# A change to a kernel

A Trainium2 kernel in raw Bass. Each change is traced through the code before it is run; then its result is given, and at the end why.

## The inputs

The reference program's inputs, by name, type and shape:

~~~text
x: float32 [100000, 32]
src: int32 [25000]
dst: int32 [25000]
edge_attr_16: float32 [25000, 16]
edge_weight: float32 [25000]
L0_gnn_kernel: float32 [16, 1024]
L0_gnn_bias: float32 [1024]
L1_gnn_W1: float32 [64, 32]
L1_gnn_b1: float32 [32]
L1_gnn_gamma1: float32 [32]
L1_gnn_beta1: float32 [32]
L1_gnn_W2: float32 [32, 32]
L1_gnn_b2: float32 [32]
L1_gnn_gamma2: float32 [32]
L1_gnn_beta2: float32 [32]
L3_gnn_beta: float32 [1]
L3_gnn_W1: float32 [32, 64]
L3_gnn_b1: float32 [64]
L3_gnn_W2: float32 [64, 32]
L3_gnn_b2: float32 [32]
~~~

## The kernel

This version passes the check below. Parts that the changes do not touch are left out, as marked.

~~~python
import concourse.bass as bass
from concourse import mybir
from contextlib import ExitStack
FP32 = mybir.dt.float32
I32 = mybir.dt.int32
F16 = mybir.dt.float16
BF16 = mybir.dt.bfloat16
ALU = mybir.AluOpType
ACT = mybir.ActivationFunctionType
AX = mybir.AxisListType
P = 128
D = 32
BOND = 16
# ... lines 14 to 19 left out
def gnn(nc, x, src, dst, attr, weight, bond_k, bond_b, w1a, b1a, g1a, be1a, w1b, b1b, g1b, be1b,
        beta3, w3a, b3a, w3b, b3b, out):
    NODES = x.shape[0]
    EDGES = src.shape[0]
    TILES = -(-EDGES // (P * 4)) * 4
    SLOTS = P * TILES
    QUADS = TILES // 4
    FULL_P = EDGES // TILES
    REST = EDGES - FULL_P * TILES
# ... lines 29 to 36 left out
    W_AT, DST_AT, X_AT = BOND, BOND + 1, BOND + 2
    ROW = X_AT + D
# ... lines 39 to 42 left out
    XROWS = 71
# ... lines 44 to 49 left out
    CHUNK = 28
    NC = TILES // CHUNK
    QUADS_C = CHUNK // 4
# ... lines 53 to 59 left out
    with ctx:
# ... lines 61 to 64 left out
        def sem(name):
            return ctx.enter_context(nc.semaphore(name))
# ... lines 67 to 69 left out
        edge_rows = dram("edge_rows", (SLOTS, ROW))
# ... lines 71 to 75 left out
        h_table = dram("h_table", (SLOTS, D))
# ... lines 77 to 81 left out
        wide_a, wide_b, wide_c = buf_ab[:, 0], buf_ab[:, 1], sb("wide_c", [P, TILES + 2, D])
        buf_a, buf_b, buf_c = (w[:, 0:TILES, :] for w in (wide_a, wide_b, wide_c))
# ... lines 84 to 86 left out
        x_live = spare[:, 0:TILES * D].rearrange("p (t d) -> p t d", d=D)
        packed = buf_ab[:, :, :, :].rearrange("p a t d -> p (a t d)")[:, 0:TILES * ROW].rearrange(
# ... lines 89 to 93 left out
        cnt, tot, run, turned_last = (early2[:, n * 896:n * 896 + w] for n, w in
                                      enumerate((LOS, LOS, LOS, 7 * P)))
# ... lines 96 to 119 left out
        src_raw = sb("src_raw", [P, TILES], I32)
# ... lines 121 to 132 left out
        live_in = live_words[:, TILES * 4:TILES * 8 + 8].rearrange("p (t k) -> p t k", k=4)
        LAST_AT, SLOT_AT, WEIGHT_AT, TAIL_AT = range(4)
# ... lines 135 to 156 left out
        mean = sb("mean", [P, TILES])
        var = sb("var", [P, TILES])
# ... lines 159 to 178 left out
        sums = sb("sums", [P, 2, D])
        bn_mean = sb("bn_mean", [P, D])
# ... lines 181 to 183 left out
        x_ring = [sb("x_ring0", [P, XROWS * D]),
                  buf_ab[:, :, :, :].rearrange("p a t d -> p (a t d)")[:, TILES * ROW:TILES * ROW + XROWS * D]]
        ps_t = [pb(f"ps_t{n}", [P, 4, P]) for n in range(2)]
        ps_u = [pb(f"ps_u{n}", [P, 2, BOND * D]) for n in range(2)]
        ps_o = [pb(f"ps_o{n}", [P, 4, P]) for n in range(2)]
        prod = x_ring[0][:, 0:2 * BOND * D].rearrange("p (t f) -> p t f", t=2)
        PART_W = CHUNK * KP // 2
        norm_parts = [wide_b.rearrange("p t d -> p (t d)")[:, n * PART_W:(n + 1) * PART_W].bitcast(BF16)
                      .rearrange("p (t n j) -> p t n j", n=PARTS, j=D) for n in range(2)]
        parts_t = [w_t[n][:, :, :].rearrange("p a b -> p (a b)").bitcast(BF16)[0:KP, :] for n in range(2)]
# ... lines 194 to 200 stand in the diff
            moves += level < ID_BITS
            crossing = max(0, level - (SORT_C.bit_length() - 1))
            if crossing:
# ... lines 204 to 209 left out
        weight_loads = [(bn_par[:, n, :], p.partition_broadcast(P)) for n, p in enumerate((g1a, be1a, g1b, be1b))]
        weight_loads.append((beta_c[:, :], beta3.partition_broadcast(P)))
        for t in range(4):
            r = slice(32 * t, 32 * t + 32)
# ... lines 214 to 218 left out
        weight_loads += [(bias_par[:, n, :], p.partition_broadcast(P)) for n, p in enumerate((b1a, b1b))]
        for n in range(PARTS):
            r = slice(D * n, D * n + D)
            weight_loads += [(bond_in[r, :], bond_k), (bias_in[r, :], bond_b)]
        for t in range(2):
            r = slice(H2 * t, H2 * t + H2)
# ... lines 225 to 232 left out
        rows_stored = sem("rows_stored")
        weights_in = sem("weights_in")
        blocks_blank = sem("blocks_blank")
        dve_step = sem("dve_step")
        bond_step = sem("bond_step")
        to_pe = sem("to_pe")
        from_pe = sem("from_pe")
# ... lines 240 to 249 left out
        x_padded = sem("x_padded")
        padded_stored = [sem(f"padded_stored{n}") for n in range(2)]
        got_rows = sem("got_rows")
# ... lines 253 to 259 stand in the diff
        state_kept = sem("state_kept")
        zeros_made = sem("zeros_made")
        zeros_stored = sem("zeros_stored")
# ... lines 263 to 265 left out
        blanks_made = sem("blanks_made")
        blanks_stored = sem("blanks_stored")
        live_put = sem("live_put")
# ... lines 269 to 275 stand in the diff
        y_made = sem("y_made")
        y_put = sem("y_put")
        y3_back = sem("y3_back")
        centred = sem("centred")
        squared = sem("squared")
# ... lines 281 to 291 left out
        lin_used = sem("lin_used")
# ... lines 293 to 299 left out
        x_added = sem("x_added")
        x_stored = [sem(f"x_stored{n}") for n in range(2)]
        out_rows = sem("out_rows")
# ... lines 303 to 309 stand in the diff
                for q in range(QUADS + 1):
                    if q < QUADS:
                        first(q, q % 2)
                    if q:
                        second(q - 1, (q - 1) % 2)
                return
            with eng.Fori(0, LOOPS) as i:
                for j in range(LOOP + 1):
                    if j < LOOP:
                        first(i * LOOP + j, j % 2)
                    if j:
                        second(i * LOOP + j - 1, (j - 1) % 2)
            first(QUADS - 1, (QUADS - 1) % 2)
            second(QUADS - 1, (QUADS - 1) % 2)
        def no_second(q, s):
# ... lines 325 to 329 left out
            with eng.Else():
                layers(TILES)
        def quad(buf, q):
# ... lines 333 to 340 stand in the diff
        @block.sync
        def _(sp):
            def by_edge(to, of):
                full = FULL_P * TILES
                yield sp.dma_start(to[0:FULL_P, 0:TILES], of[0:full].rearrange("(p t) k -> p t k", t=TILES))
                yield sp.dma_start(to[FULL_P:P, 0:REST], of[full:EDGES].unsqueeze(0))
            sp.wait_ge(keys_blank, 1)
            for to in (src_raw, key_i):
# ... lines 349 to 370 left out
                .then_inc(last_stored, 16)
            sp.wait_ge(last_stored, 32)
            full = P * XCH * XROWS
# ... lines 374 to 381 stand in the diff
            sp.dma_start(live_table[0:SLOTS].rearrange("(p t) k -> p t k", p=P), live_in[:, 0:TILES])\
                .then_inc(blanks_stored, 16)
            sp.dma_start(live_table[SLOTS:SLOTS + 2].unsqueeze(0), live_in[0:1, 0:2]).then_inc(blanks_stored, 16)
            sp.wait_ge(zeros_made, 1)
            for table in (y2_table, y3_table):
                for n in range(4):
                    sp.dma_start(table.rearrange("(p t) d -> p (t d)", p=P)[:, n * ZEROS:(n + 1) * ZEROS],
                                 x_ring[0][:, 0:ZEROS]).then_inc(zeros_stored, 16)
            sp.wait_ge(input_ready, NC)
            sp.dma_start(by_slot(h_table), buf_a).then_inc(h_stored, 16)
            sp.wait_ge(count_known, 1)
            def layers(vw):
# ... lines 394 to 397 left out
                for to, of in ((live_in[:, 0:1], before[:, 0:1]), (live_in[:, 1:1 + vw], here),
                               (live_in[0:P - 1, vw + 1:vw + 2], after[:, 0:1]),
                               (live_in[P - 1:P, vw + 1:vw + 2], live_table[last + 1:last + 2].unsqueeze(0))):
# ... lines 401 to 403 left out
                sp.wait_ge(h_put, 16 * vw)
                sp.dma_start(buf_b, by_slot(h_table)).then_inc(h_back, 16)
                sp.wait_ge(state_made, 2)
                sp.dma_start(by_slot(x2_table), x_state).then_inc(state_stored, 16)
                sp.wait_ge(h_put, 16 * vw * 2)
                sp.dma_start(buf_a, by_slot(h_table)).then_inc(h_back, 16)
# ... lines 410 to 416 stand in the diff
                sp.dma_start(buf_a, by_slot(h_table)).then_inc(h_back, 16)
                sp.wait_ge(y3_back, 16)
            narrow_or_wide(sp, layers)
        @block.scalar
        def _(act):
# ... lines 422 to 426 left out
            def load(c):
                if c >= 2:
                    act.wait_ge(x_stored[c % 2], 16 * (c // 2))
                act.dma_start(x_ring[c % 2][:, :], x_rows(x, c)).then_inc(x_loaded[c % 2], 16)
# ... lines 431 to 440 left out
            left = x_ring[XCH % 2][0:XLEFT, 0:D]
            load(0)
            act.wait_ge(last_back, 32)
            for c in range(XCH):
                if c + 1 < XCH:
                    load(c + 1)
                pad(c, x_ring[c % 2][:, :].rearrange("p (r d) -> p r d", d=D),
                    last_sb[:, c * XROWS:(c + 1) * XROWS], x_pad[c % 2], padded_rows[c])
                act.wait_ge(x_added, c + 1)
                act.dma_start(x_rows(out, c), x_ring[c % 2][:, :]).then_inc(x_stored[c % 2], 16)
# ... lines 451 to 456 left out
            normed = [0]
            def square(part):
                act.wait_ge(centred, normed[0] + part + 1)
                of = act_parts[part]
                act.activation(of[2], of[1], ACT.Square).then_inc(squared, 1)
            def root(part):
                act.wait_ge(root_ready, normed[0] + part + 1)
                v = act_parts[part][4]
                act.activation(v, v, ACT.Sqrt, bias=eps_c[:, :], scale=1.0 / D).then_inc(rooted, 1)
            def norm(parts):
                act_parts[:] = parts
                for n in range(len(parts) + 1):
                    if n < len(parts):
                        square(n)
# ... lines 471 to 476 stand in the diff
                    act.wait_ge(centred, normed[0] + n + 1)
                    act.activation(buf_b[:, a:b], buf_c[:, a:b], ACT.Square).then_inc(squared, 1)
                act.wait_ge(root_ready, normed[0] + NC)
                act.activation(bn_scale[:, :], bn_scale[:, :], ACT.Sqrt, bias=eps_c[:, :], scale=1.0 / EDGES)\
                    .then_inc(rooted, NC)
                normed[0] += NC
            def copy_turned(stage, blocks):
                def copy(q, s):
                    act.wait_ge(turned, stage * QUADS + q + 1)
                    act.wait_ge(lin_mm, stage * QUADS + q + 1)
# ... lines 487 to 489 left out
            def hidden(q, s):
                act.wait_ge(hid_mm, q + 1)
                act.wait_ge(lin_mm, 3 * QUADS + q + 1)
# ... lines 493 to 498 left out
            act_parts[:] = NORM0
            def first_parts(n):
                a, b = CHUNKS[n]
                act.wait_ge(input_ready, n + 1)
                if n >= 2:
                    act.wait_ge(turned, QUADS_C * (n - 1))
                act.activation(norm_parts[n % 2][:, :, 0], buf_a[:, a:b], ACT.Copy).then_inc(parts_first, 1)
            def second_parts(n):
                a, b = CHUNKS[n]
                act.wait_ge(rest_made, n + 1)
                act.activation(norm_parts[n % 2][:, :, 1], buf_c[:, a:b], ACT.Copy).then_inc(parts_second, 1)
# ... lines 510 to 513 left out
            for n in range(NC + 1):
                stages = [square, root, first_parts, second_parts] if n < NC else [None] * 4
                for stage, ahead in zip(stages + [None], ((), (1, 2), (3,), (4,), (5, 6, 7))):
                    for j in ahead:
                        q = QUADS_C * (n - 1) + j
                        if 0 <= q < QUADS and (n or j == QUADS_C):
                            copy_parts(q, q % 2)
                    if stage:
                        stage(n)
            normed[0] += NC
            act.wait_ge(count_known, 1)
            def relu_chunk(n, to):
                a, b = CHUNKS[n]
                relus[0] += 1
                act.wait_ge(scaled, relus[0])
                act.activation(to[:, a:b], buf_c[:, a:b], ACT.Relu).then_inc(relu_done, 1)
            relus = [0]
            def layers(vw):
# ... lines 532 to 538 stand in the diff
                relu_chunk(0, buf_a)
                for n in range(NC):
                    if n + 1 < NC:
                        relu_chunk(n + 1, buf_a)
                    for q in range(QUADS_C * n, QUADS_C * n + QUADS_C):
                        copy(q, q % 2)
# ... lines 545 to 552 stand in the diff
                first_then_second(act, copy_turned(3, 1), hidden)
                normed[0], relus[0] = NC, 0
            narrow_or_wide(act, layers)
        @block.gpsimd
        def _(gp):
# ... lines 558 to 579 left out
            def gather(to, table, rows_at, signal):
                gp.indirect_dma_start(out=to, out_offset=None, in_=table,
                                      in_offset=bass.IndirectOffsetOnAxis(ap=rows_at, axis=0),
                                      bounds_check=table.shape[0] - 1,
                                      oob_is_err=False).then_inc(signal, 16)
            def scatter(table, rows_at, of, signal):
                gp.indirect_dma_start(out=table, in_=of, in_offset=None,
                                      out_offset=bass.IndirectOffsetOnAxis(ap=rows_at, axis=0),
                                      bounds_check=table.shape[0] - 1, oob_is_err=False).then_inc(signal, 16)
# ... lines 589 to 596 stand in the diff
            gp.wait_ge(dst_known, 1)
            for n in range(2):
                gp.wait_ge(padded_stored[n], 16 * ((XCH + 2 - n) // 2))
            for t in range(TILES):
                gather(x_dst_rows[:, t, :], nodes_x, dst_index[:, t:t + 1], got_dst[t // CHUNK])
            gp.wait_ge(blanks_stored, 32)
            gp.wait_ge(rows_listed, 1)
            for t in range(TILES):
                scatter(live_table, live_index[:, t:t + 1], live_rows[:, t, :], live_put)
            gp.wait_ge(h_stored, 16)
            gp.wait_ge(zeros_stored, 16 * 8)
            gp.wait_ge(count_known, 1)
            def layers(vw):
                gathers, puts_h, puts_y = [0], [0], [0]
                def live_word(j, at):
# ... lines 612 to 623 stand in the diff
                    gp.wait_ge(y_made, puts_y[0])
                    for j in range(vw):
                        scatter(table, live_y[:, j:j + 1], wide_b[:, j, :], y_put)
                    gp.wait_ge(y_put, 16 * vw * puts_y[0])
# ... lines 628 to 630 left out
                at_live(x_live, x1_table)
                put_h()
                gp.wait_ge(state_stored, 16 * 2)
                at_live(x_live, x2_table)
                put_h()
                gp.wait_ge(state_stored, 16 * 3)
                at_live(wide_b, y1_table)
                gp.wait_ge(y_listed, 1)
                put_y(y2_table)
                at_live(wide_b, y2_table)
                put_y(y3_table)
                at_live(wide_b, y3_table)
# ... lines 643 to 645 left out
                for t in range(TILES):
                    if t % 4 == 0:
                        gp.wait_ge(lin_used, 3 * QUADS + t // 4 + 3)
                    scatter(out, tail_index[:, t:t + 1], x_state[:, t, :], out_rows)
# ... lines 650 to 652 left out
        def _(v):
            steps = [0]
            def step(ins):
                steps[0] += 1
                ins.then_inc(dve_step, 1)
            def settle():
                v.wait_ge(dve_step, steps[0])
            def link(ins):
                step(ins)
                settle()
# ... lines 663 to 667 left out
            def over_t(a, n):
                return a.unsqueeze(1).to_broadcast([P, n, D])
            step(v.memset(key_i[:, :], NODES))
            step(v.memset(src_raw[:, :], NODES))
            settle()
# ... lines 673 to 676 left out
            step(v.memset(packed, 0.0))
            settle()
# ... lines 679 to 685 left out
            settle()
            v.sem_inc(blocks_blank, 1)
            v.sem_inc(bond_step, STEPS)
            v.sem_inc(lin_used, 2)
# ... lines 690 to 697 left out
            settle()
# ... lines 699 to 714 left out
            step(v.tensor_copy(packed[:, :, 0:BOND], attr_in))
            step(v.tensor_copy(packed[:, :, W_AT], key_prev[:, :]))
            step(v.tensor_copy(packed[:, :, DST_AT], dst_index[:, :]))
            settle()
# ... lines 719 to 799 left out
            for h in range(2):
                step(v.tensor_copy(cnt[:, h * LO_H:(h + 1) * LO_H], ps_o[h][:, :, :].rearrange(
                    "p a b -> p (a b)")[:, 0:LO_H]))
            settle()
            pe_does()
            for h in range(2):
                part = slice(h * LO_H, (h + 1) * LO_H)
                step(v.tensor_copy(tot[:, part], ps_u[1][:, h, 0:LO_H]))
            settle()
            link(v.tensor_tensor_scan(run, ones_wide, tot, -1.0, op0=ALU.mult, op1=ALU.add))
            link(v.tensor_tensor(run, run, tot, ALU.subtract))
            for h in range(2):
                part = slice(h * LO_H, (h + 1) * LO_H)
                step(v.tensor_tensor(run[:, part], run[:, part], ps_u[0][:, h, 0:LO_H], ALU.add))
            step(v.tensor_scalar(cnt, cnt, 0.0, float(NOWHERE), ALU.is_equal, ALU.mult))
            settle()
# ... lines 816 to 820 left out
            settle()
# ... lines 822 to 827 left out
            for c in range(XCH):
                v.wait_ge(x_padded, 2 * c + 2)
                ring = x_ring[c % 2][:, :].rearrange("p (r d) -> p r d", d=D)
                link(v.tensor_tensor(ring, ring, over_t(idle_row[:, :], XROWS), ALU.add))
                v.sem_inc(x_added, 1)
            v.wait_ge(x_padded, 2 * XCH + 2)
            left = x_ring[XCH % 2][0:XLEFT, 0:D]
# ... lines 835 to 838 left out
            link(v.memset(x_ring[0][:, 0:ZEROS], 0.0))
# ... lines 840 to 847 left out
            step(v.memset(live_in, NOWHERE))
            step(v.tensor_copy(mean[:, :], slot_id[:, :]))
            settle()
            step(v.memset(live_in[:, :, WEIGHT_AT], 0))
            step(v.tensor_copy(live_rows[:, :, SLOT_AT], slot_id[:, :]))
            step(v.tensor_tensor(mean[:, :], mean[:, :], is_tail[:, :], ALU.mult))
            settle()
            v.sem_inc(blanks_made, 1)
            link(v.tensor_tensor_scan(own_tail[:, ::-1], not_tail[:, ::-1], mean[:, ::-1], 0.0,
# ... lines 857 to 862 left out
            step(v.tensor_reduce(out=bn_mean[:, 0:1], in_=from_prev[:, :], op=ALU.add, axis=AX.X))
            settle()
            link(v.tensor_tensor(own_tail[:, :], from_next[:, :], live[:, :], ALU.mult))
            step(v.tensor_reduce(out=bn_mean[:, 1:2], in_=own_tail[:, :], op=ALU.add, axis=AX.X))
            settle()
            link(v.tensor_tensor(bn_mean[:, 0:1], bn_mean[:, 0:1], bn_mean[:, 1:2], ALU.max))
            link(v.tensor_scalar(counts[:, 1:2], bn_mean[:, 0:1], float(RUN), None, ALU.is_gt))
# ... lines 870 to 872 left out
            step(v.tensor_copy(live_rows.bitcast(FP32)[:, :, WEIGHT_AT], rows[:, :, W_AT]))
            settle()
            v.sem_inc(dst_known, 1)
            normed = [0]
            def centre(parts, n):
                of, to, _, m, _ = parts[n]
                link(v.tensor_reduce(out=m, in_=of, op=ALU.add, axis=AX.X))
                link(v.tensor_scalar(m, m, 1.0 / D, None, ALU.mult))
                link(v.tensor_tensor(to, of, bcast(m, D), ALU.subtract))
                v.sem_inc(centred, 1)
            def spread(parts, n):
                v.wait_ge(squared, normed[0] + n + 1)
                link(v.tensor_reduce(out=parts[n][4], in_=parts[n][2], op=ALU.add, axis=AX.X))
                v.sem_inc(root_ready, 1)
            def scale(parts, n):
                _, to, _, _, var_n = parts[n]
                v.wait_ge(rooted, normed[0] + n + 1)
                link(v.reciprocal(var_n, var_n))
                link(v.scalar_tensor_tensor(to, to, 0.0, bcast(var_n, D), ALU.max, ALU.mult))
            def layer_norm(parts):
                for n in range(len(parts) + 2):
                    if n < len(parts):
                        centre(parts, n)
                    if 1 <= n <= len(parts):
                        spread(parts, n - 1)
# ... lines 898 to 917 stand in the diff
                normed[0] += NC
                link(v.reciprocal(bn_scale[:, :], bn_scale[:, :]))
                link(v.tensor_tensor(bn_scale[:, :], bn_scale[:, :], bn_par[:, 2 * n, :], ALU.mult))
            def batch_apply(n, chunk):
                a, b = CHUNKS[chunk]
# ... lines 923 to 930 stand in the diff
                    v.tensor_tensor(buf_c[:, bass.ds(q * 4, 4), :], ps_o[s][:, 0, :].rearrange(
                        "p (t d) -> p t d", d=D), over_t(bias_par[:, stage - 1, :], 4), ALU.add)\
                        .then_inc(lin_used, 1)
                return move
            def add_carry(buf, came, ops, cols):
                if cols.stop - cols.start > RUN:
                    for d in range(D):
                        step(v.scalar_tensor_tensor(buf[:, cols, d], came[:, cols], carry[:, d:d + 1],
                                                    buf[:, cols, d], ops[0], ops[1]))
                    settle()
                else:
                    part = x_ring[0][:, 0:RUN * D].rearrange("p (t d) -> p t d", d=D)
                    link(v.tensor_tensor(part, over_t(carry[:, :], RUN), bcast(came[:, cols], D), ops[0]))
                    link(v.tensor_tensor(buf[:, cols], buf[:, cols], part, ops[1]))
            def group_prefix(buf, run, of=None, largest=False, live_sums=False):
# ... lines 946 to 950 left out
                on = on[:, 0:buf.shape[1]]
                of = buf if of is None else of
                for d in range(D):
                    step(v.tensor_tensor_scan(buf[:, :, d], on, of[:, :, d], start, op0=ops[0], op1=ops[1]))
                step(v.memset(carry_t[:, 0:1], start))
                settle()
# ... lines 957 to 961 left out
                add_carry(buf, came, ops, slice(0, run))
            def tails_back(to, of, run):
                link(v.tensor_tensor(to[:, :, :], of[:, :, :], bcast(is_tail[:, :], D), ALU.mult))
# ... lines 965 to 967 left out
                settle()
                carry_back()
                add_carry(to, from_next, (ALU.mult, ALU.add), slice(TILES - run, TILES))
            def bond_quad(q, s):
                for h in range(2):
# ... lines 973 to 975 left out
                    v.tensor_tensor(prod[:, :, :].rearrange("p t (k i) -> p t k i", k=BOND),
                                    ps_u[h][:, :, :].rearrange("p t (k i) -> p t k i", k=BOND),
                                    bcast(rows[:, bass.ds(t, 2), 0:BOND], D), ALU.mult).then_inc(bond_step, 1)
                    v.wait_ge(bond_step, done + 1)
                    v.tensor_reduce(out=buf_c[:, bass.ds(t, 2), :],
                                    in_=prod[:, :, :].rearrange("p t (k i) -> p t i k", k=BOND),
                                    op=ALU.add, axis=AX.X).then_inc(bond_step, 1)
                    v.wait_ge(bond_step, done + 2)
                v.wait_ge(lin_mm, q + 3)
                v.tensor_tensor(quad(buf_c, q), quad(buf_c, q), ps_o[s][:, 0, :], ALU.add)\
# ... lines 986 to 988 left out
            for n in range(PARTS):
                step(v.tensor_copy(bond_parts[:, n:n + 1, :], w))
                step(v.tensor_copy(bias_parts[:, n:n + 1, :], b))
                settle()
                if n + 1 < PARTS:
                    step(v.tensor_tensor(w, w, bond_parts[:, n:n + 1, :], ALU.subtract))
                    step(v.tensor_tensor(b, b, bias_parts[:, n:n + 1, :], ALU.subtract))
                    settle()
            v.wait_ge(zeros_stored, 16 * 8)
            def rest(n):
                a, b = CHUNKS[n]
                v.wait_ge(parts_first, n + 1)
                link(v.tensor_tensor(buf_c[:, a:b], buf_a[:, a:b], norm_parts[n % 2][:, :, 0], ALU.subtract))
                v.sem_inc(rest_made, 1)
            def third_parts(n):
                a, b = CHUNKS[n]
                v.wait_ge(parts_second, n + 1)
                link(v.tensor_tensor(norm_parts[n % 2][:, :, 2], buf_c[:, a:b], norm_parts[n % 2][:, :, 1],
                                     ALU.subtract))
                v.sem_inc(parts_made, 1)
            def scale_first(n):
                scale(NORM0, n)
                v.sem_inc(input_ready, 1)
            def list_live():
                step(v.tensor_copy(live_rows[:, :, LAST_AT], x_dst_rows[:, :, D]))
                step(v.tensor_scalar(own_tail[:, :], x_dst_rows[:, :, D], float(SLOTS), None, ALU.is_lt))
                settle()
# ... lines 1016 to 1019 left out
                link(v.tensor_tensor(bn_mean[:, 0:1], ps_rank[:, 0:1], counts[:, 0:1], ALU.subtract))
                link(v.tensor_scalar(own_tail[:, :], own_tail[:, :], bn_mean[:, 0:1], float(NOWHERE),
# ... lines 1022 to 1025 left out
                link(v.tensor_scalar(bn_mean[:, 0:1], ps_rank[:, 1:2], float(P * NARROW), None, ALU.is_gt))
                link(v.tensor_scalar(bn_mean[:, 1:2], ps_rank[:, 2:3], 0.0, None, ALU.is_gt))
                link(v.tensor_tensor(wide_i[0:1, :], bn_mean[0:1, 0:1], bn_mean[0:1, 1:2], ALU.add))
                v.sem_inc(count_known, 1)
            for n in range(NC + 1):
                if n < NC:
                    v.wait_ge(got_dst[n], 16 * CHUNK)
                    centre(NORM0, n)
                if n == LISTED_IN:
                    v.wait_ge(got_dst[NC - 1], 16 * CHUNK)
                    list_live()
                stages = (lambda n: spread(NORM0, n), scale_first, rest, third_parts, lambda n: None)
                for stage, quads in zip(stages, ((0, 1), (2,), (3,), (4,), (5, 6))):
                    for j in quads:
                        q = QUADS_C * (n - 1) + j
                        if n:
                            bond_quad(q, q % 2)
                    if n < NC:
                        stage(n)
            normed[0] += NC
            v.sem_inc(lin_used, QUADS)
            v.wait_ge(h_stored, 16)
# ... lines 1048 to 1056 stand in the diff
                link(v.memset(x_live[:, 0:vw], 0.0))
                v.sem_inc(blanked, 1)
                tails_back(buf_b, buf_a, run)
                v.sem_inc(state_spread, 1)
                v.wait_ge(live_back, 16 * 4)
                before, here, after = (live_in[:, n:n + vw, TAIL_AT] for n in range(3))
                step(v.tensor_tensor(live_goes[:, 0:vw], here, before, ALU.is_equal))
                step(v.tensor_tensor(live[:, 0:vw], here, after, ALU.is_equal))
                settle()
# ... lines 1066 to 1069 left out
                settle()
                v.sem_inc(y_listed, 1)
                link(v.tensor_copy(wide[:, :], live_from[:, vw - 1:vw].to_broadcast([P, D])))
                pe_does()
                link(v.tensor_copy(live_whole[:, :], ps_small[0:D, :]))
# ... lines 1075 to 1095 stand in the diff
                v.wait_ge(relu_done, 2 * NC)
# ... lines 1097 to 1120 stand in the diff
                link(v.tensor_scalar(buf_a, buf_a, 0.0, MSG_EPS, ALU.max, ALU.add))
                link(v.tensor_scalar(buf_b, buf_a, beta_c[:, :], None, ALU.mult))
                group_prefix(buf_c, run, of=buf_b, largest=True)
                tails_back(buf_d, buf_c, run)
                for a, b in CHUNKS:
                    link(v.tensor_tensor(buf_b[:, a:b], buf_b[:, a:b], buf_d[:, a:b], ALU.subtract))
                    v.sem_inc(exp_ready, 1)
                for n, (a, b) in enumerate(CHUNKS):
                    v.wait_ge(exp_done, n + 1)
                    step(v.tensor_tensor(buf_a[:, a:b], buf_a[:, a:b], buf_b[:, a:b], ALU.mult))
                settle()
                group_prefix(buf_a, run)
                group_prefix(buf_b, run)
                def divide(n):
                    a, b = CHUNKS[n]
                    link(v.tensor_scalar(buf_b[:, a:b], buf_b[:, a:b], 1e-30, None, ALU.max))
                    link(v.reciprocal(buf_b[:, a:b], buf_b[:, a:b]))
                    link(v.tensor_tensor(buf_a[:, a:b], buf_a[:, a:b], buf_b[:, a:b], ALU.mult))
                    v.sem_inc(input_ready, 1)
                def add_quad(q, s):
                    v.wait_ge(lin_mm, 3 * QUADS + q + 3)
                    v.tensor_tensor(quad(x_state, q), quad(x_state, q), ps_o[s][:, 0, :], ALU.add)\
                        .then_inc(lin_used, 1)
                divide(0)
                for n in range(NC):
                    if n + 1 < NC:
                        divide(n + 1)
                    for q in range(QUADS_C * n, QUADS_C * n + QUADS_C):
                        add_quad(q, q % 2)
                small[0], steps[0], normed[0] = started
            started = (small[0], steps[0], normed[0])
            narrow_or_wide(v, layers)
        @block.tensor
        def _(pe):
# ... lines 1155 to 1168 left out
            def group_carry(buf, last=TILES - 1):
                turn_wide(buf[:, last, :])
                turn_back(carry_t[:, 0:P])
            def tail_carry(buf):
                turn_wide(buf[:, 0, :])
                turn_back(carry_t[:, 1:P + 1])
            def over_edges():
                asked()
                pe.matmul(ps_small[:, 0:D], ones[:, :], sums[:, 0, :], start=True, stop=False)
                pe.matmul(ps_small[:, 0:D], ones_full[:, :], sums[:, 1, :], start=False, stop=True)\
                    .then_inc(from_pe, 1)
            def turn(stage, *bufs):
                def one(q, s):
                    pe.wait_ge(copied, stage * QUADS + q + 1)
                    for n, buf in enumerate(bufs):
                        last = pe.transpose(ps_t[s][:, n, :], quad(buf, q), ident[:, :])
                    last.then_inc(turned, 1)
                return one
            def turn_chunks(stage, signal, before):
                def one(q, s):
                    if q % QUADS_C == 0:
                        pe.wait_ge(signal, before + q // QUADS_C + 1)
                    turn(stage, buf_a)(q, s)
                return one
            def ready(stage, q):
                pe.wait_ge(copied, stage * QUADS + q + 3)
                if stage:
                    pe.wait_ge(lin_used, stage * QUADS + q + 1)
            def turn_parts(q, s):
                if q % QUADS_C == 0:
                    pe.wait_ge(parts_made, q // QUADS_C + 1)
                pe.wait_ge(copied, q + 1)
                for t in range(4):
                    parts = norm_parts[q // QUADS_C % 2][:, 4 * q % CHUNK + t].rearrange("p n j -> p (n j)")
                    last = pe.transpose(ps_parts[s][:, t * P:(t + 1) * P], parts, ident_half[:, :])
                last.then_inc(turned, 1)
            def bond_products(q, s):
                ready(0, q)
                for h in range(2):
                    pe.wait_ge(bond_step, STEPS * q + 1 + 2 * h)
                    for t in range(2):
                        norm = parts_t[s][:, (2 * h + t) * P:(2 * h + t + 1) * P]
                        for n in range(PARTS):
                            last = pe.matmul(ps_u[h][:, t, :], norm, bond_parts[:, n, :],
# ... lines 1213 to 1215 left out
                for t in range(4):
                    norm = parts_t[s][:, t * P:(t + 1) * P]
                    for n in range(PARTS):
                        last = pe.matmul(ps_o[s][:, 0, D * t:D * t + D], norm, bias_parts[:, n, :],
                                         start=n + t == 0, stop=n + t == PARTS + 2)
                last.then_inc(lin_mm, 1)
            def pair_products(q, s):
                ready(1, q)
                pe.matmul(ps_o[s][:, 0, :], w_t[s][:, 0, :], w1s_bd[:, :], start=True, stop=False)
                pe.matmul(ps_o[s][:, 0, :], w_t[s][:, 1, :], w1d_bd[:, :], start=False, stop=True)\
                    .then_inc(lin_mm, 1)
            def second_products(q, s):
                ready(2, q)
                pe.matmul(ps_o[s][:, 0, :], w_t[s][:, 0, :], w2_bd[:, :], start=True, stop=True)\
                    .then_inc(lin_mm, 1)
            def mlp_products(q, s):
                ready(3, q)
                pe.wait_ge(hid_done, q + 1)
                for u in range(2):
                    r = slice(64 * u, 64 * u + 64)
# ... lines 1236 to 1238 left out
                pe.matmul(ps_o[s][:, 0, :], ones[0:1, :], b3b_row[:, :], start=True, stop=False)
                for u in range(2):
                    last = pe.matmul(ps_o[s][:, 0, H2 * u:H2 * u + H2], r_t[s][:, u, :], w3b_bd[:, :],
# ... lines 1242 to 1250 left out
            def count(t, s, start=False, stop=False):
                pe.wait_ge(hot_made, 2 * t + 2)
                for h in range(2):
                    last = pe.matmul(ps_o[h][:, :, :].rearrange("p a b -> p (a b)")[:, 0:LO_H], hot_hi[s][:, :],
# ... lines 1255 to 1277 left out
            asked()
            pe.matmul(ps_small[:, 0:D], rb3a_w[:, :], w3b_bd[0:H2, 0:D], start=True, stop=False)
            pe.matmul(ps_small[:, 0:D], ones[0:1, :], b3b_row[:, 0:D], start=False, stop=True).then_inc(from_pe, 1)
# ... lines 1281 to 1287 stand in the diff
                        .then_inc(from_pe, 1)
                turn_parts(q, s)
            first_then_second(None, count_then_turn, bond_products)
            pe.wait_ge(count_known, 1)
            def layers(vw):
                group_carry(buf_c)
                tail_carry(buf_b)
                turn_wide(wide[:, :])
                pe.wait_ge(input_ready, NC + 1)
                first_then_second(None, turn(1, buf_a, buf_b), pair_products)
                over_edges()
                over_edges()
                first_then_second(None, turn_chunks(2, relu_done, 0), second_products)
                over_edges()
                over_edges()
                group_carry(buf_c)
                group_carry(buf_c)
                for _ in range(2):
                    group_carry(wide_b, vw - 1)
                group_carry(buf_c)
                tail_carry(buf_d)
                group_carry(buf_a)
                group_carry(buf_b)
                first_then_second(None, turn_chunks(3, input_ready, NC + 1), mlp_products)
# ... lines 1312 to 1335 left out
~~~

## The check

Each version is built for the chip and then run in the instruction-level simulator with its race detector on. The run must end, and the outputs must be finite and agree with the reference within bounds. A version can fail by a data race, a semaphore race, a deadlock, NaN or inf, wrong values, a read of memory that it has not written, or a refusal by the build. The simulator fills memory that was never written with NaN and refuses most reads of bytes that still belong to an earlier tile.

## Change 1, to the kernel above

~~~diff
--- before.py
+++ after.py
@@ -194,7 +194,9 @@
         ps_parts = [ps_t[n][:, 0:2, :].rearrange("p a b -> p (a b)").bitcast(BF16)[0:KP, :] for n in range(2)]
         ps_key = ps_t[0][:, 0:2, :].rearrange("p a b -> p (a b)")
         ps_small = ps_t[1][:, 0, :]
-        ps_rank = ps_o[1][:, 3, 0:3]
+        LISTED_IN = NC - 3
+        LISTED_AT = QUADS_C * (LISTED_IN - 1) + 1
+        ps_rank = ps_o[LISTED_AT % 2][:, 3, 0:3]
         key_pair = (key_a, key_b)
         moves, key_turned = 0, []
         for level in range(1, ID_BITS + 1):
@@ -253,7 +255,7 @@
         dst_known = sem("dst_known")
         last_known = sem("last_known")
         got_dst = [sem(f"got_dst{c}") for c in range(NC)]
-        got_xs = sem("got_xs")
+        got_src = [sem(f"got_src{c}") for c in range(NC)]
         state_made = sem("state_made")
         state_stored = sem("state_stored")
         state_spread = sem("state_spread")
@@ -269,7 +271,7 @@
         live_back = sem("live_back")
         blanked = sem("blanked")
         y_listed = sem("y_listed")
-        got_live = sem("got_live")
+        got_live = [sem(f"got_live{n}") for n in range(2)]
         h_made = sem("h_made")
         h_put = sem("h_put")
         h_back = sem("h_back")
@@ -303,7 +305,6 @@
         final_made = sem("final_made")
         block = ctx.enter_context(nc.Block())
         CHUNKS = [(t, t + CHUNK) for t in range(0, TILES, CHUNK)]
-        LISTED_IN = NC - 2
         STEPS = 5
         def first_then_second(eng, first, second):
             if eng is None:
@@ -333,8 +334,10 @@
             return buf[:, bass.ds(q * 4, 4), :].rearrange("p t d -> p (t d)")
         def slots_norm(of, to, sq):
             return [(of[:, a:b], to[:, a:b], sq[:, a:b], mean[:, a:b], var[:, a:b]) for a, b in CHUNKS]
+        def halves(vw):
+            return slice(0, vw // 2), slice(vw // 2, vw)
         def live_norm(vw):
-            return [tuple(a[:, 0:vw] for a in (x_live, wide_b, wide_c, mean, var))]
+            return [tuple(a[:, half] for a in (x_live, wide_b, wide_c, mean, var)) for half in halves(vw)]
         NORM0 = slots_norm(x_dst, buf_a, buf_c)
         def bcast(a, n):
             return a.unsqueeze(len(a.shape)).to_broadcast(list(a.shape) + [n])
@@ -374,8 +377,10 @@
             sp.dma_start(last_sb[:, :], node_last[0:full].rearrange("(p r) -> p r", p=P)).then_inc(last_back, 16)
             sp.dma_start(last_left[:, :], node_last[full:NODES].unsqueeze(1)).then_inc(last_back, 16)
             sp.wait_ge(packed_done, 1)
-            sp.wait_ge(got_xs, 16 * TILES)
-            sp.dma_start(edge_rows.rearrange("(p t) r -> p t r", p=P), packed).then_inc(rows_stored, 16)
+            for (a, b), got in zip(CHUNKS, got_src):
+                sp.wait_ge(got, 16 * CHUNK)
+                sp.dma_start(edge_rows.rearrange("(p t) r -> p t r", p=P)[:, a:b], packed[:, a:b])\
+                    .then_inc(rows_stored, 16)
             def by_slot(table):
                 return table.rearrange("(p t) d -> p t d", p=P)
             sp.wait_ge(blanks_made, 1)
@@ -410,7 +415,7 @@
                 sp.wait_ge(state_made, 3)
                 sp.dma_start(by_slot(y1_table), buf_c).then_inc(state_stored, 16)
                 sp.wait_ge(y_put, 16 * vw * 2)
-                sp.wait_ge(h_made, 3)
+                sp.wait_ge(h_made, 6)
                 sp.wait_ge(state_stored, 16 * 3)
                 sp.dma_start(buf_c, by_slot(y3_table)).then_inc(y3_back, 16)
                 sp.wait_ge(h_put, 16 * vw * 3)
@@ -471,6 +476,12 @@
                     if n:
                         root(n - 1)
                 normed[0] += len(parts)
+            def norm_halves(vw):
+                act_parts[:] = live_norm(vw)
+                for n in range(2):
+                    square(n)
+                    root(n)
+                normed[0] += 2
             act_parts = []
             def edge_norm():
                 for n, (a, b) in enumerate(CHUNKS):
@@ -532,7 +543,7 @@
                 act.wait_ge(state_spread, 1)
                 act.activation(x_state, buf_b, ACT.Copy).then_inc(state_kept, 1)
                 norm(slots_norm(x_state, buf_a, buf_c))
-                norm(live_norm(vw))
+                norm_halves(vw)
                 first_then_second(act, copy_turned(1, 2), no_second)
                 edge_norm()
                 copy = copy_turned(2, 1)
@@ -545,8 +556,8 @@
                 edge_norm()
                 for n in range(NC):
                     relu_chunk(n, buf_c)
-                norm(live_norm(vw))
-                norm(live_norm(vw))
+                norm_halves(vw)
+                norm_halves(vw)
                 for n, (a, b) in enumerate(CHUNKS):
                     act.wait_ge(exp_ready, n + 1)
                     act.activation(buf_b[:, a:b], buf_b[:, a:b], ACT.Exp).then_inc(exp_done, 1)
@@ -589,8 +600,8 @@
             gp.wait_ge(edges_blank, 1)
             gp.wait_ge(src_in, 16 * 4)
             for t in range(TILES):
-                gather(packed[:, t, X_AT:ROW], x, src_raw[:, t:t + 1], got_xs)
-            gp.wait_ge(rows_stored, 16)
+                gather(packed[:, t, X_AT:ROW], x, src_raw[:, t:t + 1], got_src[t // CHUNK])
+            gp.wait_ge(rows_stored, 16 * NC)
             gp.wait_ge(src_known, 1)
             for t in range(TILES):
                 gather(rows[:, t, :], edge_rows, row_index[:, t:t + 1], got_rows)
@@ -612,12 +623,13 @@
                     return live_in[:, 1 + j, at:at + 1]
                 def at_live(buf, table):
                     for j in range(vw):
-                        gather(buf[:, j, :], table, live_word(j, LAST_AT), got_live)
+                        gather(buf[:, j, :], table, live_word(j, LAST_AT), got_live[j // (vw // 2)])
                 def put_h():
                     puts_h[0] += 1
-                    gp.wait_ge(h_made, puts_h[0])
-                    for j in range(vw):
-                        scatter(h_table, live_word(j, SLOT_AT), wide_b[:, j, :], h_put)
+                    for n, half in enumerate(halves(vw)):
+                        gp.wait_ge(h_made, 2 * puts_h[0] + n - 1)
+                        for j in range(half.start, half.stop):
+                            scatter(h_table, live_word(j, SLOT_AT), wide_b[:, j, :], h_put)
                     gp.wait_ge(h_put, 16 * vw * puts_h[0])
                 def put_y(table):
                     puts_y[0] += 1
@@ -898,20 +910,34 @@
                     if n >= 2:
                         scale(parts, n - 2)
                 normed[0] += len(parts)
-            def over_edges(buf):
-                by_channel = buf[:, :, :].rearrange("p t d -> p d t")
-                step(v.tensor_reduce(out=sums[:, 0, :], in_=by_channel[:, :, 0:REST], op=ALU.add, axis=AX.X))
-                step(v.tensor_reduce(out=sums[:, 1, :], in_=by_channel[:, :, REST:TILES], op=ALU.add, axis=AX.X))
+            edges = sorted({a for a, _ in CHUNKS} | {REST, TILES})
+            PIECES = list(zip(edges, edges[1:]))
+            HEAD = edges.index(REST)
+            piece_sums = x_ring[0][:, 0:D * len(PIECES)].rearrange("p (d n) -> p d n", d=D)
+            def sum_chunk(buf, chunk):
+                for n, (a, b) in enumerate(PIECES):
+                    if CHUNKS[chunk][0] <= a < CHUNKS[chunk][1]:
+                        step(v.tensor_reduce(out=piece_sums[:, :, n], in_=buf[:, a:b, :].rearrange("p t d -> p d t"),
+                                             op=ALU.add, axis=AX.X))
+            def over_edges():
+                settle()
+                step(v.tensor_reduce(out=sums[:, 0, :], in_=piece_sums[:, :, 0:HEAD], op=ALU.add, axis=AX.X))
+                step(v.tensor_reduce(out=sums[:, 1, :], in_=piece_sums[:, :, HEAD:], op=ALU.add, axis=AX.X))
                 settle()
                 pe_does()
             def batch_scale(n):
-                over_edges(buf_c)
+                over_edges()
                 link(v.tensor_scalar(bn_mean[:, :], ps_small[:, 0:D], 1.0 / EDGES, None, ALU.mult))
-                for a, b in CHUNKS:
-                    link(v.tensor_tensor(buf_c[:, a:b], buf_c[:, a:b], over_t(bn_mean[:, :], b - a), ALU.subtract))
-                    v.sem_inc(centred, 1)
-                v.wait_ge(squared, normed[0] + NC)
-                over_edges(buf_b)
+                for c in range(NC + 1):
+                    if c < NC:
+                        a, b = CHUNKS[c]
+                        link(v.tensor_tensor(buf_c[:, a:b], buf_c[:, a:b], over_t(bn_mean[:, :], b - a),
+                                             ALU.subtract))
+                        v.sem_inc(centred, 1)
+                    if c:
+                        v.wait_ge(squared, normed[0] + c)
+                        sum_chunk(buf_b, c - 1)
+                over_edges()
                 link(v.tensor_copy(bn_scale[:, :], ps_small[:, 0:D]))
                 v.sem_inc(root_ready, NC)
                 v.wait_ge(rooted, normed[0] + NC)
@@ -923,8 +949,11 @@
                 link(v.tensor_tensor(buf_c[:, a:b], buf_c[:, a:b], over_t(bn_scale[:, :], b - a), ALU.mult))
                 link(v.tensor_tensor(buf_c[:, a:b], buf_c[:, a:b], over_t(bn_par[:, 2 * n + 1, :], b - a), ALU.add))
                 v.sem_inc(scaled, 1)
-            def settle_takes(stage):
-                v.wait_ge(lin_used, (stage + 1) * QUADS + 2)
+            def take_chunk(stage, n):
+                for q in range(QUADS_C * n, QUADS_C * n + QUADS_C):
+                    take(stage)(q, q % 2)
+                v.wait_ge(lin_used, stage * QUADS + QUADS_C * (n + 1) + 2)
+                sum_chunk(buf_c, n)
             def take(stage):
                 def move(q, s):
                     v.wait_ge(lin_mm, stage * QUADS + q + 3)
@@ -1048,9 +1077,25 @@
             def layers(vw):
                 run = RUN if vw == NARROW else TILES
                 passes = [0]
-                def live_arrived():
+                def as_live_arrive(take_half):
                     passes[0] += 1
-                    v.wait_ge(got_live, 16 * vw * passes[0])
+                    for n, half in enumerate(halves(vw)):
+                        v.wait_ge(got_live[n], 16 * (vw // 2) * passes[0])
+                        take_half(n, half)
+                def norm_live(n, half):
+                    parts = live_norm(vw)
+                    centre(parts, n)
+                    spread(parts, n)
+                    scale(parts, n)
+                    normed[0] += n * len(parts)
+                    v.sem_inc(h_made, 1)
+                def weigh_live(n, half):
+                    link(v.tensor_tensor(wide_b[:, half], wide_b[:, half],
+                                         bcast(live_weight[:, half], D), ALU.mult))
+                def add_and_norm_live(n, half):
+                    link(v.tensor_tensor(x_live[:, half], x_live[:, half], wide_b[:, half], ALU.add))
+                    norm_live(n, half)
+                live_weight = live_in.bitcast(FP32)[:, 1:1 + vw, WEIGHT_AT]
                 group_prefix(buf_c, run)
                 link(v.tensor_tensor(buf_a, x_src, buf_c, ALU.add))
                 v.sem_inc(state_made, 1)
@@ -1075,21 +1120,18 @@
                 v.wait_ge(state_kept, 1)
                 v.wait_ge(state_stored, 16)
                 layer_norm(slots_norm(x_state, buf_a, buf_c))
-                live_arrived()
-                layer_norm(live_norm(vw))
-                v.sem_inc(h_made, 1)
+                as_live_arrive(norm_live)
                 v.wait_ge(h_back, 16)
                 v.sem_inc(input_ready, 1)
-                first_then_second(v, no_second, take(1))
-                settle_takes(1)
+                for n in range(NC):
+                    take_chunk(1, n)
                 batch_scale(0)
                 batch_apply(0, 0)
+                batch_apply(0, 1)
                 for n in range(NC):
-                    if n + 1 < NC:
-                        batch_apply(0, n + 1)
-                    for q in range(QUADS_C * n, QUADS_C * n + QUADS_C):
-                        take(2)(q, q % 2)
-                settle_takes(2)
+                    if n + 2 < NC:
+                        batch_apply(0, n + 2)
+                    take_chunk(2, n)
                 batch_scale(1)
                 for n in range(NC):
                     batch_apply(1, n)
@@ -1097,24 +1139,17 @@
                 group_prefix(buf_c, run)
                 link(v.tensor_tensor(x_state, x_state, buf_c, ALU.add))
                 v.sem_inc(state_made, 1)
-                live_arrived()
-                layer_norm(live_norm(vw))
-                v.sem_inc(h_made, 1)
+                as_live_arrive(norm_live)
                 v.wait_ge(h_back, 32)
                 link(v.tensor_tensor(buf_c, buf_a, bcast(weight_s[:, :], D), ALU.mult))
                 group_prefix(buf_c, run)
                 v.sem_inc(state_made, 1)
                 for turn in range(2):
-                    live_arrived()
-                    link(v.tensor_tensor(wide_b[:, 0:vw], wide_b[:, 0:vw],
-                                         bcast(live_in.bitcast(FP32)[:, 1:1 + vw, WEIGHT_AT], D), ALU.mult))
+                    as_live_arrive(weigh_live)
                     group_prefix(wide_b[:, 0:vw], vw, live_sums=True)
                     v.sem_inc(y_made, 1)
-                live_arrived()
-                link(v.tensor_tensor(x_live[:, 0:vw], x_live[:, 0:vw], wide_b[:, 0:vw], ALU.add))
                 v.wait_ge(state_stored, 16 * 3)
-                layer_norm(live_norm(vw))
-                v.sem_inc(h_made, 1)
+                as_live_arrive(add_and_norm_live)
                 v.wait_ge(y3_back, 16)
                 link(v.tensor_tensor(x_state, x_state, buf_c, ALU.add))
                 v.wait_ge(h_back, 48)
@@ -1281,7 +1316,7 @@
             turn_wide(wide[:, :])
             turn_back(carry_t[:, 1:P + 1])
             def count_then_turn(q, s):
-                if q == QUADS_C * (LISTED_IN - 1) + 1:
+                if q == LISTED_AT:
                     asked()
                     pe.matmul(ps_rank[:, 0:1], upper[:, :], counts[:, 0:1], start=True, stop=True)
                     pe.matmul(ps_rank[:, 1:3], ones[:, :], counts[:, :], start=True, stop=True)\
~~~

### Trace

1. The diff in order.
   - `LISTED_IN` becomes `NC - 3`, and `ps_rank` moves to bank `ps_o[LISTED_AT % 2]`.
   - `got_xs` becomes one `got_src` per chunk, and `got_live` becomes two semaphores.
   - `halves`, and a two-part `live_norm`.
   - sp: `packed` is stored in NC pieces, and `h_made` 3 becomes 6.
   - act: `norm_halves`.
   - gp: per-chunk and per-half signals, and `put_h` by halves.
   - DVE: `piece_sums` in `x_ring[0]`, `sum_chunk`, `over_edges`, `batch_scale`, `take_chunk`, and the live passes by half.
   - PE: `LISTED_AT`.

2. How large is NC? `x_ring[1]` needs TILES*50 + 2272 words within `buf_ab`, whose size is 2*(TILES+2)*32 = 64*TILES + 128. So 14*TILES >= 2144, TILES >= 154, and with CHUNK 28, NC >= 6. `LISTED_IN` is then at least 3. Take NC = 7 for the hand runs: `LISTED_IN` = 4 and `LISTED_AT` = 7*3+1 = 22, bank `ps_o[0]`.

3. Does the count matmul collide with bond results? PE at q=22 runs `asked()`, writes `ps_rank`, then `turn_parts(22)` and `bond_products(21)`. DVE calls `list_live` at n=4 before that trip's quads; quads 0..20 are issued in trips 1 to 3. Quad 20 used `ps_o[0]`, and DVE has waited for its read, on `bond_step`, before it makes the request. `bond_products(21)` writes `ps_o[1]`, not the bank DVE reads. `bond_products(22)` returns to `ps_o[0]` but waits `bond_step >= 5*22+1 = 111`. With 5 preloaded, 21 quads give 110, so 111 needs the first step of quad 21, issued after `list_live`. The old fixed bank would have met quad 21; the parity expression removes that. The Trainium skill says two engines in one bank and quadrant collide; here they are separated by waits.

4. Can the earlier list deadlock? PE must get past q=21. `turn_parts(21)` needs `parts_made` 4, from `third_parts(3)` in trip n=3. `bond_products(20)` needs `copied` 23, meaning copy 20, issued by act in its trip n=3 (j=6). `list_live` waits `got_dst[NC-1]`, whose gathers gp issues without asking DVE for anything inside the loop. No cycle appears.

5. `got_src`: gather t signals chunk t//28. sp waits 16*28 on each chunk and stores `packed[:, a:b]`. Chunk 0 is stored while later gathers write other columns. The stores give 16*7 = 112, and gp waits `rows_stored` at `16 * NC`, the full total. `buf_ab` is next overwritten by `centre(NORM0, 0)` after `got_dst[0]`, whose gathers come behind that wait on gp. Any further `rows_stored` waiter in the omitted lines cannot be judged.

6. `got_live[j // (vw // 2)]` stays in 0..1 for even vw. TILES is a multiple of 4; NARROW's definition is left out. Pass k waits 16*(vw//2)*k on each semaphore. Could a later pass raise the count early? After each `at_live`, gp waits for `h_made` or `y_made`, which DVE raises only after its waits, so the count is exact.

7. `h_made`: DVE raises it once per half, 1..6. `put_h` waits 2k+n-1: 1, 2, then 3, 4, then 5, 6. Scattering half 0 reads `wide_b[:, 0:vw//2]` while DVE and act work on half 1's columns, so there is no overlap. sp reloads through `h_put >= 16*vw*k`, the total. Is an `h_table` load still reading when pass 2 scatters? DVE waits `h_back` 16 before going on to `h_made` 3, and `h_back` 32 before `state_made` 3, ahead of `h_made` 5. Closed.

8. Norm counters. With base B, `norm_live(0)` waits squared B+1 and rooted B+1 and adds 0 to `normed`; `norm_live(1)` waits B+2 and adds 2. Act does square 0 at centred B+1, root 0 at root_ready B+1, then square 1, root 1, and adds 2. Both sides total NC+2, then NC twice, then 2 and 2. Act never blocks on half 1 before root 0, so the serial order on DVE is satisfiable.

9. Does act's square into `wide_c` now start too soon? It may run before half 1 is gathered. In pass 1 `buf_c` was scratch of a finished `layer_norm`. In pass 2 `buf_c` was already added into `x_state`. In pass 3 it is the source of the `y1_table` store; `v.wait_ge(state_stored, 16 * 3)` now stands before `as_live_arrive(add_and_norm_live)`, so the store is over. sp's `y3_table` load into `buf_c` waits `h_made` 6, past both spreads, the last readers of the squares. In that pass, half 1 of `wide_b` may still be arriving while half 0 is normalised; the columns differ.

10. `weigh_live` multiplies each half after its own arrival, and `group_prefix` runs after both. `live_weight` is only a view made early; `live_back` is waited for before its first read.

11. `take_chunk(1, n)`: `lin_used` begins at 2, gains QUADS from the explicit increment after the bond loop, and one per take. The wait at QUADS + 7(n+1) + 2 equals what exists after chunk n's last take: n=0 gives QUADS+9, the last gives 2*QUADS+2. So `sum_chunk` sees finished writes. Stage 2 works the same way.

12. `piece_sums` uses D words per piece, at most 8 pieces, 256 of 2272 words. The pieces cut at chunk starts and REST, so each lies in exactly one chunk. `piece_sums[:, :, 0:HEAD]` covers columns below REST and the rest covers those above, matching the old two sums. Should REST be 0, the first slice would be empty; `to[FULL_P:P, 0:REST]` in the passing code implies it is not. Every piece is written before `over_edges`, which settles first. Of the other tenants of `x_ring[0]`, `prod` and `part` are DVE scratch outside these spans; the zero stores were waited for by `zeros_stored`.

13. `batch_scale`: chunk c is centred and signalled, then the wait is squared >= normed+c, so `sum_chunk(buf_b, c-1)` follows act's square of chunk c-1. At c=NC all seven are covered. Refilling `piece_sums` follows the settle and `pe_does` of the first `over_edges`.

14. Stage 2: applies run two chunks ahead. Take n overwrites `buf_c` chunk n, but its products came from `turn_chunks` behind `relu_done`, so act's read of that chunk is past. `batch_apply(0, n+2)` touches another chunk. Act waits only for `scaled` values that now come sooner, which cannot block it.

15. The count matmul on its parity bank and the half-wise `wide_b` traffic are the riskiest new accesses. The first is closed by `pe.wait_ge(bond_step, STEPS * q + 1 + 2 * h)`, the second by separate `got_live` and stepped `h_made` waits. Nothing printed breaks; the remaining doubt lies in omitted lines such as NARROW's parity and other `rows_stored` waiters. The forecast is a pass.

Verdict before the run: it passes the check (chance of passing: 80 in 100).

### Result

The version passed the check.

## Why change 1 passed

A near version failed with a data race:

~~~text
PsumBankConflict: PSUM bank conflict (core 0): DVE READ(ps_o1) and the earlier PE WRITE(ps_o1) both use PSUM bank 7, partitions 0-31, and nothing orders them: the earlier instruction is PE instruction #1050 and engine DVE is only synchronized with PE instructions through #1031.
Prior Instruction I-18879 :  PE Matmult out=[dt.float32@ps_o1_set:[[512, 128], [1, 32]]] in=[dt.bfloat16@bias_parts_set+64:[[96, 96], [1, 32]], dt.bfloat16@w_t1_set:[[512, 96], [1, 128]]] start_tensor_calc=False stop_tensor_calc=False tile_size=(128, 128) tile_position=(0, 0) 
[cut]
~~~

From that version to this one:

~~~diff
--- before.py
+++ after.py
@@ -195,5 +195,7 @@
         ps_key = ps_t[0][:, 0:2, :].rearrange("p a b -> p (a b)")
         ps_small = ps_t[1][:, 0, :]
-        ps_rank = ps_o[1][:, 3, 0:3]
+        LISTED_IN = NC - 3
+        LISTED_AT = QUADS_C * (LISTED_IN - 1) + 1
+        ps_rank = ps_o[LISTED_AT % 2][:, 3, 0:3]
         key_pair = (key_a, key_b)
         moves, key_turned = 0, []
@@ -304,5 +306,4 @@
         block = ctx.enter_context(nc.Block())
         CHUNKS = [(t, t + CHUNK) for t in range(0, TILES, CHUNK)]
-        LISTED_IN = NC - 3
         STEPS = 5
         def first_then_second(eng, first, second):
@@ -1316,5 +1317,5 @@
             turn_back(carry_t[:, 1:P + 1])
             def count_then_turn(q, s):
-                if q == QUADS_C * (LISTED_IN - 1) + 1:
+                if q == LISTED_AT:
                     asked()
                     pe.matmul(ps_rank[:, 0:1], upper[:, :], counts[:, 0:1], start=True, stop=True)
~~~

The tightest place is the list count, now moved one chunk earlier. PE writes `ps_rank` at `q == LISTED_AT`, then runs `bond_products(q - 1)`. DVE issues `list_live` before quad `LISTED_AT - 1`. With `STEPS` = 5 and five preloaded steps, the `bond_step` waits of that product are all already met by the earlier quads, so none of them holds it behind DVE's read of the counts.

`ps_rank = ps_o[LISTED_AT % 2][:, 3, 0:3]` therefore puts the counts in the other bank. The next product in the counts' bank, `bond_products(LISTED_AT)`, waits for a `bond_step` that DVE raises only after `list_live`.

The near version moved `LISTED_IN` but kept `ps_o[1]`. Its message names a DVE read and a PE matmul on `ps_o1`, bank 7, with `bias_parts` and `w_t1` as inputs: an odd quad's bias product. The DVE read is that of `ps_rank`, since the bank of `ps_rank` is the only access that the repair changes. This fits an odd NC, for which `QUADS_C * (LISTED_IN - 1) + 1` is even under `NC - 3` and odd under the old `NC - 2`, where `ps_o[1]` was right.

The conflict rule is in the message; the Trainium skill's PSUM page agrees that two engines need ordering by bank and quadrant, even at different columns.

On a chip. No chip run of this version is shown, and a pass in the simulator leaves that open.

The trace in hindsight. The forecast was right. Step 3 decided it: it found that `bond_products(21)` can run before DVE's read, that the old fixed bank would meet it, and that bank parity plus 111 against 110 closes the case. NC = 7 there was assumed; the near message fits odd NC.

Step 14 is false in "Act waits only for `scaled` values": the same act loop runs `copy(q, q % 2)`, which also waits on `turned` and `lin_mm`. Step 5 is false to the letter in "`buf_ab` is next overwritten by `centre(NORM0, 0)`": `x_ring[1]` also lies in `buf_ab` and is loaded before that, but it starts past `packed`, so the stored bytes are safe.

Steps 5 and 6 rested partly on left-out lines: other `rows_stored` waiters and NARROW's parity. The pass settles these for the simulated inputs and the paths they took only; other inputs are not run.

To carry over. When a PSUM result borrowed from a two-bank rotation is moved to another loop trip, recompute which bank the next unblocked product writes, and find the wait that holds the first product returning to the borrowed bank.
